# A change to a kernel

A Trainium2 kernel in raw Bass. Each change is traced through the code before it is run; then its result is given, and at the end why.

## The inputs

The reference program's inputs, by name, type and shape:

~~~text
L0_attn_resid_pre: float32 [4, 1024, 256]
L0_attn_W_Q: float32 [16, 256, 128]
L0_attn_W_K: float32 [16, 256, 128]
L0_attn_W_V: float32 [16, 256, 128]
L0_attn_W_O: float32 [16, 128, 256]
L0_attn_b_Q: float32 [16, 128]
L0_attn_b_K: float32 [16, 128]
L0_attn_b_V: float32 [16, 128]
L0_attn_b_O: float32 [256]
L0_ffn_wq_gate: int32 [704, 256]
L0_ffn_s_gate: float32 [704]
L0_ffn_wq_up: int32 [704, 256]
L0_ffn_s_up: float32 [704]
L0_ffn_wq_down: int32 [256, 704]
L0_ffn_s_down: float32 [256]
~~~

## The kernel

This version passes the check below. Parts that the changes do not touch are left out, as marked.

~~~python
from contextlib import ExitStack
import concourse.bass as bass
from concourse import mybir
ALU = mybir.AluOpType
ACT = mybir.ActivationFunctionType
AX_X = mybir.AxisListType.X
F32 = mybir.dt.float32
F32R = mybir.dt.float32r
BF16 = mybir.dt.bfloat16
I32 = mybir.dt.int32
P = 128
BATCH, SEQ, DM = 4, 1024, 256
HEADS, DH = 16, 128
HID = 704
TILES = SEQ // P
KD = DM // P
PAIRS = HEADS // 2
ITER_HEADS = 4
ITERS = HEADS // ITER_HEADS
SLOTS = ITER_HEADS * TILES
HALF = SEQ // 2
HT = -(-HID // P)
HT_AT = [min(P * t, HID - P) for t in range(HT)]
EPS_LN = 1e-5
EPS_ATTN = 1e-6
# ... lines 26 to 29 left out
W_CHUNK = WO_W
# ... lines 31 to 33 left out
BIAS_W = 2 * DH + 4
FIRST_SLOT = 5
CHUNKS = [-(-(i + 1) // 4) for i in range(TILES)]
# ... lines 37 to 39 left out
ITER_PAIRS = SLOTS // 2
ITER_PJ = 4 * ITER_HEADS
# ... lines 42 to 44 left out
SCORE_RING, TP_RING, RAW_RING, VRAW_RING, GU_RING, ACC_RING, Y_RING = 2, 2, 2, 1, 2, 4, 1
WS_RING, FW_RING = 2, 4
E_RING = 4
def chunks_until(tile):
    return (tile // TILES) * HEAD_CHUNKS + CHUNKS_BEFORE[tile % TILES] + CHUNKS[tile % TILES]
def tile_chunks(tile):
    blocks = tile % TILES + 1
    at = chunks_until(tile) - CHUNKS[tile % TILES]
    return [(at + c, 4 * c, min(4, blocks - 4 * c)) for c in range(CHUNKS[tile % TILES])]
def pj_at(slot, last):
    if slot < 0 or slot % TILES >= 4 or (last and slot >= SLOTS - TILES):
        return None
    head = slot // TILES + 1
    return 4 * head + slot % TILES, head, slot % TILES
def vp_at(slot, last):
    if slot < 0 or slot % TILES not in (4, 6) or (last and slot >= SLOTS // 2):
        return None
    head = slot // TILES
    pair, unit = head // 2 + 1, 2 * (head % 2) + (slot % TILES - 4) // 2
    return 4 * pair + unit, pair, unit
def build(nc, x, w_attn, biases, bo, rope_cos, rope_sin, mask, w_gu, w_dn, s_gu, s_dn, ident, out):
    with ExitStack() as ctx:
# ... lines 67 to 70 left out
        def sem(name):
            return ctx.enter_context(nc.semaphore(name))
        xt = sb("xt", [P, 2, KD, SEQ], F32R)
        acc = sb("acc", [P, TILES, DM])
        cos_t = sb("cos_t", [P, SEQ])
        sin_t = sb("sin_t", [P, SEQ])
        wqkv = sb("wqkv", [P, 2, 2, KD, 3, 2 * DH], F32R)
# ... lines 78 to 82 left out
        raw = sb("raw", [P, RAW_RING, HALF])
        swp = sb("swp", [P, RAW_RING, HALF])
        w_stage = sb("w_stage", [P, WS_RING, W_CHUNK])
        vraw = sb("vraw", [P, 2, 2 * DH])
        e_sb = sb("e_sb", [P, E_RING, SEQ])
        sg = sb("sg", [P, E_RING, SEQ], BF16)
        bias_sb = sb("bias_sb", [P, 2, BIAS_W])
        bo_sb = sb("bo_sb", [P, DM])
        sdn_sb = sb("sdn_sb", [P, DM])
        sgu_sb = sb("sgu_sb", [P, 2, HT])
        mask_sb = sb("mask_sb", [P, P], BF16)
# ... lines 94 to 96 left out
        row_sum = sb("row_sum", [P, 2 * TILES])
        den = sb("den", [P, 2 * TILES])
        rinv = sb("rinv", [P, 2 * TILES])
# ... lines 100 to 102 left out
        xn = e_sb[:, :, :].rearrange("p a n -> p (a n)")[:, 0:TILES * DM].rearrange("p (t d) -> p t d", d=DM)
# ... lines 104 to 110 left out
        fw = [(w_gu[:, HID * j:HID * (j + 1)], [gu_hl[q][:, j // 2, j % 2, :] for q in range(2)]) for j in range(2 * KD)]
# ... lines 112 to 115 left out
        sc = ps("sc", [P, SCORE_RING, SEQ])
        tp = ps("tp", [P, TP_RING, 512])
        zp = ps("zp", [P, 512])
        mb = ps("mb", [P, 512])
        const_in = sem("const_in")
        passed = sem("passed")
        ws_in = [sem(f"ws_in{k}") for k in range(WS_RING)]
        ws_hi = sem("ws_hi")
# ... lines 124 to 129 stand in the diff
        ln_var = sem("ln_var")
        ln_std = sem("ln_std")
        ln_rstd = sem("ln_rstd")
        xn_ready = sem("xn_ready")
        lt_ready = sem("lt_ready")
        lt_hi = sem("lt_hi")
        lt_lo = sem("lt_lo")
# ... lines 137 to 144 stand in the diff
        vp_ready = sem("vp_ready")
        vraw_ready = sem("vraw_ready")
        v_hi = sem("v_hi")
        v_lo = sem("v_lo")
        score_ready = sem("score_ready")
        sign_ready = sem("sign_ready")
        sign_masked = sem("sign_masked")
        abs_ready = sem("abs_ready")
        negmax_ready = sem("negmax_ready")
        exp_ready = sem("exp_ready")
        w_ready = sem("w_ready")
        sum_done = sem("sum_done")
# ... lines 157 to 162 left out
        den_ready = sem("den_ready")
        rinv_ready = sem("rinv_ready")
# ... lines 165 to 167 left out
        fw_in = [sem(f"fw_in{k}") for k in range(FW_RING)]
# ... lines 169 to 172 left out
        h_ready = sem("h_ready")
        h_hi = sem("h_hi")
        h_lo = sem("h_lo")
        dn_ready = sem("dn_ready")
        y_scaled = sem("y_scaled")
        y_done = sem("y_done")
        y_out = sem("y_out")
        CONSTS = 7
        def w_target(ring, chunk, part):
            if chunk == W_CHUNKS - 1:
                return wo[:, ring, part].rearrange("p h n -> p (h n)")
            return wqkv[:, ring, part].rearrange("p k m n -> p (k m n)")[:, W_CHUNK * chunk:W_CHUNK * (chunk + 1)]
# ... lines 185 to 194 stand in the diff
        @block.sync
        def _(sp):
            for dst, src in ((id_sb[:, :], ident), (cos_t[:, :], rope_cos), (sin_t[:, :], rope_sin),
                             (bo_sb[:, :], bo),
                             (sdn_sb[:, :], s_dn), (sgu_sb[:, :, :], s_gu), (mask_sb[:, :], mask)):
                sp.dma_start(dst, src).then_inc(const_in, 16)
            def load_weights(n, m, chunk, ring):
                at, size = W_CHUNK * chunk, W_CHUNK
                sp.wait_ge(ws_lo, n + 1)
                src = w_attn[m:m + 1, :, at:at + size] if isinstance(m, int) else w_attn[bass.ds(m, 1), :, at:at + size]
                take_waits(sp)
                sp.dma_start(w_stage[:, ring, :], src.rearrange("a p n -> (a p) n")).then_inc(ws_in[ring], 16)
# ... lines 207 to 213 stand in the diff
                    load_weights(W_CHUNKS * m + chunk, m, chunk, chunk % WS_RING)
            def swap(n, c):
                sp.wait_ge(raw_ready, n + 1)
                sp.wait_ge(qk_lo, n + 1)
                r = c % RAW_RING
                for h in range(2):
                    sp.dma_start(swp[64 * h:64 * h + 64, r, :], raw[64 - 64 * h:128 - 64 * h, r, :])\
                        .then_inc(swap_in[r], 16)
            def slot(s, it, g, last):
# ... lines 223 to 226 left out
                if ws and not (last and s + 2 > LAST_SLOT):
                    k, chunk = ws
                    m = k if last else g * 2 + k + 2
                    if chunk == 0:
                        sp.wait_ge(raw_ready, it * ITER_PJ + 4 * (2 * k + 2))
                        take_waits(sp)
                        load_biases(m, k % 2)
                    load_weights(it * ITER_WS + W_CHUNKS * (k + 2) + chunk, m, chunk, chunk % WS_RING)
            with sp.Fori(0, BATCH) as b:
                for c in range(4):
                    swap(b * 64 + c, c)
                for s in range(FIRST_SLOT):
                    slot(s, b * ITERS, None, False)
                with sp.Fori(0, ITERS - 1) as g:
                    for s in range(FIRST_SLOT, FIRST_SLOT + SLOTS):
                        slot(s, b * ITERS + g, g, False)
                for s in range(FIRST_SLOT, LAST_SLOT + 1):
# ... lines 244 to 250 stand in the diff
                for n in range(FW_RING, len(fw)):
# ... lines 252 to 257 stand in the diff
                    sp.dma_start(out[bass.ds(b, 1), HALF * c:HALF * (c + 1), :].rearrange("a (t p) d -> p (a t) d", p=P),
# ... lines 259 to 268 stand in the diff
                for n, (a, c) in enumerate(((0, 0), (0, 1), (1, 0))):
                    last = nc.tensor.matmul(dst, stat[a], mov[c], start=start and n == 0, stop=stop and n == 2,
                                            skip_group_check=not check)
                return last
            bank_user = [None]
# ... lines 274 to 293 stand in the diff
            def scores(tile, it):
                head, i = tile // TILES, tile % TILES
                if i in (0, 4):
                    pe.wait_ge(qk_lo, it * ITER_PJ + 4 * head + i // 2 + 2 + RAW_RING)
                pe.wait_ge(negmax_ready, it * SLOTS + tile + 1)
                keys = P * (i + 1)
                for c in range(-(-keys // 512)):
# ... lines 301 to 305 left out
            def transposes(tile, it):
                i = tile % TILES
                order = [i] + list(range(i)) if i % 2 else list(range(i + 1))
                pe.wait_ge(w_ready, it * SLOTS + tile + 1)
# ... lines 310 to 316 left out
            def weigh_values(pr, it):
                head, p = pr // 4, pr % 4
                pe.wait_ge(wt_lo, it * ITER_CHUNKS + chunks_until(2 * pr + 1) + TP_RING)
                if p == 0 and head % 2 == 0:
                    pe.wait_ge(v_lo, it * ITER_VP + 2 * head + 4 + VRAW_RING)
                pe.wait_ge(acc_done, it * ITER_PAIRS + pr + ACC_RING)
# ... lines 323 to 327 left out
            def project_out(pr, it):
                head = pr // 4
                pe.wait_ge(z_lo, it * ITER_PAIRS + pr + 1)
                if pr % 8 == 0:
                    pe.wait_ge(ws_lo, it * ITER_WS + W_CHUNKS * (head // 2 + 1) + WS_RING)
# ... lines 333 to 336 left out
            def slot(s, it, last):
# ... lines 338 to 346 left out
                if pj:
                    n, head, c = pj
                    if c == 0 and head % 2 == 0:
                        pe.wait_ge(ws_lo, it * ITER_WS + W_CHUNKS * (head // 2 + 1) - 1 + WS_RING)
                    project_qk(it * ITER_PJ + n, head // 2 % 2, head % 2, c)
                if vp:
                    n, pair, unit = vp
                    if unit == 0:
                        pe.wait_ge(ws_lo, it * ITER_WS + W_CHUNKS * (pair + 1) - 1 + WS_RING)
                    project_v(it * ITER_VP + n, pair % 2, unit)
            def norm_transposes(ln):
                for n in range(2 * KD):
                    half, k = n // KD, n % KD
                    if k == 0:
                        pe.wait_ge(xn_ready, ln * 2 + half + 1)
                    pe.wait_ge(lt_lo, ln * 4 + n + 1)
                    for j in range(4):
                        last = nc.tensor.transpose(tp[:, n % TP_RING, P * j:P * (j + 1)],
                                                   xn[:, 4 * half + j, P * k:P * (k + 1)], id_sb[:, :])
                    last.then_inc(lt_ready, 1)
            def gate_up(u, b):
                c, h = u // HT, u % HT
                pe.wait_ge(h_ready, b * 2 * HT + u + 1)
                for m in range(2):
                    for k in range(KD):
                        last = product(sc[:, u % 2, 512 * m:512 * (m + 1)],
                                       [gu_hl[q][:, k, m, HT_AT[h]:HT_AT[h] + P] for q in range(2)],
                                       [xt[:, q, k, HALF * c:HALF * (c + 1)] for q in range(2)], k == 0, k == KD - 1)
                last.then_inc(gu_ready, 1)
            def down(u, b):
                c, h = u // HT, u % HT
                rows = slice(P * h - HT_AT[h], P)
                pe.wait_ge(h_lo, b * 2 * HT + u + 1 + GU_RING)
                if h == 0 and c == 1:
                    pe.wait_ge(y_scaled, b * 4 + 2)
                for t in range(4):
                    last = product(tp[:, t // 2, 256 * (t % 2):256 * (t % 2 + 1)],
                                   [h_hl[q][rows, h, P * t:P * (t + 1)] for q in range(2)],
                                   [dn_hl[q][rows, h, :] for q in range(2)],
                                   start=h == 0 and t % 2 == 0, stop=h == HT - 1, check=False)
                if h == HT - 1:
                    last.then_inc(dn_ready, 1)
            pe.wait_ge(const_in, 16 * CONSTS)
            with pe.Fori(0, BATCH) as b:
# ... lines 391 to 402 stand in the diff
                    it = b * ITERS + g
                    bank_user[0] = (vraw_ready, it * ITER_VP + vp_at(FIRST_SLOT - 1, False)[0] + 1)
                    for s in range(FIRST_SLOT, FIRST_SLOT + SLOTS):
                        slot(s, it, False)
                it = b * ITERS + ITERS - 1
                bank_user[0] = (vraw_ready, it * ITER_VP + vp_at(FIRST_SLOT - 1, False)[0] + 1)
                for s in range(FIRST_SLOT, LAST_SLOT + 1):
                    slot(s, it, True)
                norm_transposes(b * 2 + 1)
# ... lines 412 to 437 stand in the diff
                copy(qk[:, ring, c % 2, 0, HALF * (c // 2):HALF * (c // 2 + 1)], swp[:, c % 2, :]).then_inc(qk_hi, 1)
            def v_high(n, ring, unit):
                act.wait_ge(vraw_ready, n + 1)
# ... lines 441 to 446 stand in the diff
                keys = P * (tile % TILES + 1)
# ... lines 448 to 453 stand in the diff
            def wt_high(tile, it):
                i = tile % TILES
                for n, first, count in tile_chunks(tile):
                    at = first + 1 - i % 2
                    act.wait_ge(tp_ready, it * ITER_CHUNKS + n + 1)
                    copy(wt[:, tile // 2 % 2, 0, at:at + count, P * (i % 2):P * (i % 2 + 1)],
                         tp[:, n % TP_RING, 0:P * count].rearrange("p (j n) -> p j n", n=P)).then_inc(wt_hi, 1)
            def slot(s, it, last):
# ... lines 462 to 464 left out
                if pj:
                    n, head, c = pj
                    if c == 0 and head % 2 == 0:
                        act.wait_ge(bias_in[head // 2 % 2], it * 16 + 16 * (head // 4 + 1))
                    raw_out(it * ITER_PJ + n, c, head)
                if not (last and s >= SLOTS):
# ... lines 471 to 476 stand in the diff
                    qk_high(it * ITER_PJ + n, c, head % 2)
                if not (last and s + 2 >= SLOTS):
                    signs(s + 2, it)
                if vp:
                    n, pair, unit = vp
                    v_high(it * ITER_VP + n, pair % 2, unit)
                ws = w_split_at(s)
                if ws:
                    k, chunk = ws
                    if chunk == W_CHUNKS - 1:
                        act.wait_ge(wo_ready, it * ITER_PAIRS + 8 * (k + 1))
                    n = W_CHUNKS * (k + 2) + chunk
                    weights_high(it * ITER_WS + n, it * (ITER_WS // WS_RING) + n // WS_RING + 1, k % 2, chunk, n % WS_RING)
            def ffn_weights_high(n, b):
                act.wait_ge(fw_in[n % FW_RING], b * (16 * len(range(n % FW_RING, len(fw), FW_RING))) + 16 * (n // FW_RING + 1))
# ... lines 492 to 516 stand in the diff
                    slot(s, b * ITERS, False)
                with act.Fori(0, ITERS - 1) as g:
                    for s in range(FIRST_SLOT, FIRST_SLOT + SLOTS):
                        slot(s, b * ITERS + g, False)
                for s in range(FIRST_SLOT, LAST_SLOT + 1):
# ... lines 522 to 528 stand in the diff
                    nc.scalar.activation(raw[:, u % 2, :], sc[:, u % 2, 0:512], ACT.Silu,
                                         scale=sgu_sb[:, 0, u % HT:u % HT + 1]).then_inc(silu_ready, 1)
                silu(0)
# ... lines 532 to 537 stand in the diff
        def _(dve):
            def low(dst, whole, high):
                return nc.vector.tensor_tensor(dst, whole, high.bitcast(F32), ALU.subtract)
            for s, depth in ((negmax_ready, SCORE_RING), (wt_lo, TP_RING), (qk_lo, RAW_RING),
# ... lines 542 to 548 stand in the diff
                take_waits(dve)
                for t in range(TILES):
# ... lines 551 to 556 stand in the diff
                for t in range(TILES):
                    last = nc.vector.tensor_scalar(xn[:, t, :], src[:, t, :], mv[:, t, 0:1], rstd[:, 0, t:t + 1],
# ... lines 559 to 607 stand in the diff
                for j in range(2):
                    row = acc[:, 2 * (pr % 4) + j, :]
                    last = nc.vector.scalar_tensor_tensor(row, zp[:, 256 * j:256 * (j + 1)], rinv[:, at + j:at + j + 1], row,
                                                          ALU.mult, ALU.add)
                last.then_inc(acc_done, 1)
            def z_low(pr, it):
                dve.wait_ge(z_hi, it * ITER_PAIRS + pr + 1)
                low(zt[:, pr % 2, 1, :], zp[:, 0:256], zt[:, pr % 2, 0, :]).then_inc(z_lo, 1)
            def wt_low(tile, it):
                i = tile % TILES
                for n, first, count in tile_chunks(tile):
                    at = first + 1 - i % 2
                    dve.wait_ge(wt_hi, it * ITER_CHUNKS + n + 1)
# ... lines 621 to 644 stand in the diff
                    n, head, c = pj
                    qk_low(it * ITER_PJ + n, c, head % 2)
            def ffn_weights_low(n, b):
                dve.wait_ge(fw_hi, b * len(fw) + n + 1)
# ... lines 649 to 669 stand in the diff
                    for s in range(FIRST_SLOT, FIRST_SLOT + SLOTS):
                        slot(s, b * ITERS + g, False)
                for s in range(FIRST_SLOT, LAST_SLOT + 1):
                    slot(s, b * ITERS + ITERS - 1, True)
# ... lines 674 to 682 stand in the diff
                    nc.vector.scalar_tensor_tensor(swp[:, u % 2, :], sc[:, u % 2, 512:1024], sgu_sb[:, 1, u % HT:u % HT + 1],
                                                   raw[:, u % 2, :], ALU.mult, ALU.mult).then_inc(h_ready, 1)
                def output(c):
                    dve.wait_ge(dn_ready, b * 2 + c + 1)
                    for j in range(2):
                        n = b * 4 + 2 * c + j
                        dve.wait_ge(y_done, n + 1)
                        for k in range(2):
                            last = nc.vector.tensor_tensor(vraw[:, k, :], tp[:, j, 256 * k:256 * (k + 1)], sdn_sb[:, :], ALU.mult)
                        last.then_inc(y_scaled, 1)
                        dve.wait_ge(y_scaled, n + 1)
                        rows = acc[:, 4 * c + 2 * j:4 * c + 2 * j + 2, :]
# ... lines 695 to 703 stand in the diff
            for s, depth in ((rot_done, RAW_RING), (v_lo, VRAW_RING), (h_lo, GU_RING), (ws_lo, WS_RING)):
                pool.sem_inc(s, depth)
            for r in range(2):
                for q in range(2):
                    nc.gpsimd.memset(wt[:, r, q, 0, 0:P].bitcast(F32), 0.0).then_inc(zero_done, 1)
            def weights_low(n, pair_ring, chunk, ring):
                pool.wait_ge(ws_hi, n + 1)
                nc.gpsimd.tensor_tensor(w_target(pair_ring, chunk, 1), w_stage[:, ring, :],
                                        w_target(pair_ring, chunk, 0).bitcast(F32), ALU.subtract).then_inc(ws_lo, 1)
# ... lines 713 to 725 stand in the diff
                at = slice(2 * unit, 2 * unit + 2)
                nc.gpsimd.tensor_tensor(v_sb[:, ring, 1, at, :], vraw[:, :, :], v_sb[:, ring, 0, at, :].bitcast(F32),
                                        ALU.subtract).then_inc(v_lo, 1)
            def weights(tile, it):
                keys = P * (tile % TILES + 1)
                pool.wait_ge(exp_ready, it * SLOTS + tile + 1)
                e = e_sb[:, tile % E_RING, 0:keys]
                nc.gpsimd.tensor_tensor(e, e, sg[:, tile % E_RING, 0:keys], ALU.mult).then_inc(w_ready, 1)
            def slot(s, it, last):
                if not (last and s >= SLOTS):
                    weights(s, it)
# ... lines 737 to 743 stand in the diff
                    n, pair, unit = vp
                    v_low(it * ITER_VP + n, pair % 2, unit)
                ws = w_split_at(s)
                if ws:
# ... lines 748 to 758 stand in the diff
                    for s in range(FIRST_SLOT, FIRST_SLOT + SLOTS):
                        slot(s, b * ITERS + g, False)
                for s in range(FIRST_SLOT, LAST_SLOT + 1):
                    slot(s, b * ITERS + ITERS - 1, True)
                for u in range(2 * HT):
                    pool.wait_ge(h_hi, b * 2 * HT + u + 1)
                    nc.gpsimd.tensor_tensor(h_hl[1][:, u % HT, :], swp[:, u % 2, :], h_hl[0][:, u % HT, :].bitcast(F32),
                                            ALU.subtract).then_inc(h_lo, 1)
def kernel(L0_attn_resid_pre, L0_attn_W_Q, L0_attn_W_K, L0_attn_W_V, L0_attn_W_O, L0_attn_b_Q, L0_attn_b_K, L0_attn_b_V,
# ... lines 768 to 790 left out
    hidden = np.concatenate([np.arange(a, a + P) for a in HT_AT])
# ... lines 792 to 806 left out
~~~

## The check

Each version is built for the chip and then run in the instruction-level simulator with its race detector on. The run must end, and the outputs must be finite and agree with the reference within bounds. A version can fail by a data race, a semaphore race, a deadlock, NaN or inf, wrong values, a read of memory that it has not written, or a refusal by the build. The simulator fills memory that was never written with NaN and refuses most reads of bytes that still belong to an earlier tile.

## Change 1, to the kernel above

~~~diff
--- before.py
+++ after.py
@@ -124,6 +124,7 @@
         ws_lo = sem("ws_lo")
         bias_in = [sem(f"bias_in{k}") for k in range(2)]
         x_in = sem("x_in")
+        acc_in = sem("acc_in")
         acc_init = sem("acc_init")
         ln_stat = sem("ln_stat")
         ln_aggr = sem("ln_aggr")
@@ -137,8 +138,7 @@
         pj_ready = sem("pj_ready")
         raw_ready = sem("raw_ready")
         swap_in = [sem(f"swap_in{k}") for k in range(RAW_RING)]
-        cos_done = sem("cos_done")
-        sin_done = sem("sin_done")
+        parts_done = sem("parts_done")
         rot_done = sem("rot_done")
         qk_hi = sem("qk_hi")
         qk_lo = sem("qk_lo")
@@ -185,10 +185,14 @@
         def w_split_at(slot):
             if slot < FIRST_SLOT:
                 return None
-            for chunk, at in enumerate((8, 10, 12, 20)):
+            for chunk, at in enumerate((8, 9, 15, 20)):
                 if slot >= at and (slot - at) % (2 * TILES) == 0:
                     return (slot - at) // (2 * TILES), chunk
             return None
+        def first_qk_bank(c):
+            return sc[:, c // 2, 512 * (c % 2):512 * (c % 2 + 1)]
+        def first_v_bank(unit):
+            return zp if unit % 2 else mb
         def take_waits(eng):
             eng.sem_inc(passed, 1)
         block = ctx.enter_context(nc.Block())
@@ -207,7 +211,8 @@
             def load_biases(m, ring):
                 src = biases[m:m + 1, :, :] if isinstance(m, int) else biases[bass.ds(m, 1), :, :]
                 sp.dma_start(bias_sb[:, ring, :], src.rearrange("a p n -> (a p) n")).then_inc(bias_in[ring], 16)
-            sp.dma_start(xn, x[0, :, :].rearrange("(t p) d -> p t d", p=P)).then_inc(x_in, 16)
+            for dst, s in ((xn, x_in), (acc[:, :, :], acc_in)):
+                sp.dma_start(dst, x[0, :, :].rearrange("(t p) d -> p t d", p=P)).then_inc(s, 16)
             for m in range(2):
                 load_biases(m, m)
                 for chunk in range(W_CHUNKS):
@@ -244,7 +249,7 @@
                     slot(s, b * ITERS + ITERS - 1, None, True)
                     if s == SLOTS + 1:
                         sp.wait_ge(tp_ready, b * ITERS * ITER_CHUNKS + ITERS * ITER_CHUNKS)
-                        sp.wait_ge(sum_done, b * ITERS * SLOTS + ITERS * SLOTS)
+                        sp.wait_ge(sum_done, b * ITERS * SLOTS + ITERS * SLOTS + E_RING)
                         for n in range(FW_RING):
                             src = fw[n][0]
                             sp.dma_start(fw_stage[n][:, 0:src.shape[1]].bitcast(I32), src).then_inc(fw_in[n], 16)
@@ -252,6 +257,9 @@
                     src = fw[n][0]
                     sp.wait_ge(fw_lo, b * len(fw) + n - FW_RING + 1)
                     sp.dma_start(fw_stage[n % FW_RING][:, 0:src.shape[1]].bitcast(I32), src).then_inc(fw_in[n % FW_RING], 16)
+                x_next = x[bass.ds((b + 1) % BATCH, 1), :, :]
+                sp.wait_ge(lt_ready, b * 8 + 8)
+                sp.dma_start(xn, x_next.rearrange("a (t p) d -> p (a t) d", p=P)).then_inc(x_in, 16)
                 for c in range(2):
                     sp.wait_ge(y_done, b * 4 + 2 * c + 2 + Y_RING)
                     take_waits(sp)
@@ -259,10 +267,10 @@
                                  acc[:, 4 * c:4 * c + 4, :]).then_inc(y_out, 16)
                 sp.wait_ge(y_out, b * 32 + 32)
                 take_waits(sp)
-                sp.dma_start(xn, x[bass.ds((b + 1) % BATCH, 1), :, :].rearrange("a (t p) d -> p (a t) d", p=P))\
-                    .then_inc(x_in, 16)
+                sp.dma_start(acc[:, :, :], x_next.rearrange("a (t p) d -> p (a t) d", p=P)).then_inc(acc_in, 16)
             sp.wait_ge(y_out, 16 * 2 * BATCH)
             sp.wait_ge(x_in, 16 * (BATCH + 1))
+            sp.wait_ge(acc_in, 16 * (BATCH + 1))
         @block.tensor
         def _(pe):
             def product(dst, stat, mov, start=True, stop=True, check=True):
@@ -274,20 +282,24 @@
             def wait_bank():
                 if bank_user[0]:
                     pe.wait_ge(*bank_user[0])
-            def project_qk(n, ring, h, c):
-                wait_bank()
+            def project_qk(n, ring, h, c, bank=None):
+                if bank is None:
+                    wait_bank()
+                    bank = mb[:, :]
                 mat, half = 1 - c % 2, c // 2
                 for k in range(KD):
-                    last = product(mb[:, :], [wqkv[:, ring, q, k, mat, DH * h:DH * (h + 1)] for q in range(2)],
+                    last = product(bank, [wqkv[:, ring, q, k, mat, DH * h:DH * (h + 1)] for q in range(2)],
                                    [xt[:, q, k, HALF * half:HALF * (half + 1)] for q in range(2)], k == 0, k == KD - 1)
                 last.then_inc(pj_ready, 1)
                 bank_user[0] = (raw_ready, n + 1)
-            def project_v(n, ring, unit):
-                wait_bank()
+            def project_v(n, ring, unit, bank=None):
+                if bank is None:
+                    wait_bank()
+                    bank = mb
                 for j in range(2):
                     t = 2 * unit + j
                     for k in range(KD):
-                        last = product(mb[:, 256 * j:256 * (j + 1)], [xt[:, q, k, P * t:P * (t + 1)] for q in range(2)],
+                        last = product(bank[:, 256 * j:256 * (j + 1)], [xt[:, q, k, P * t:P * (t + 1)] for q in range(2)],
                                        [wqkv[:, ring, q, k, 2, :] for q in range(2)], k == 0, k == KD - 1)
                 last.then_inc(vp_ready, 1)
                 bank_user[0] = (vraw_ready, n + 1)
@@ -391,12 +403,19 @@
                 norm_transposes(b * 2)
                 pe.wait_ge(lt_lo, b * 8 + 4 + TP_RING)
                 pe.wait_ge(ws_lo, b * (ITERS * ITER_WS) + W_CHUNKS - 1 + WS_RING)
-                bank_user[0] = None
                 for c in range(4):
-                    project_qk(b * 64 + c, 0, 0, c)
-                    project_v(b * 32 + c, 0, c)
+                    project_qk(b * 64 + c, 0, 0, c, first_qk_bank(c))
+                    if c:
+                        if c > 2:
+                            pe.wait_ge(vraw_ready, b * 32 + c - 2)
+                        project_v(b * 32 + c - 1, 0, c - 1, first_v_bank(c - 1))
+                pe.wait_ge(vraw_ready, b * 32 + 2)
+                project_v(b * 32 + 3, 0, 3, first_v_bank(3))
+                pe.wait_ge(raw_ready, b * 64 + 4)
                 for tile in range(2):
                     scores(tile, b * ITERS)
+                pe.wait_ge(vraw_ready, b * 32 + 4)
+                bank_user[0] = None
                 for s in range(FIRST_SLOT):
                     slot(s, b * ITERS, False)
                 with pe.Fori(0, ITERS - 1) as g:
@@ -412,26 +431,29 @@
                 pe.wait_ge(lt_lo, b * 8 + 8 + TP_RING)
                 pe.wait_ge(fw_lo, b * len(fw) + 2 * KD)
                 gate_up(0, b)
+                gate_up(1, b)
                 pe.wait_ge(fw_lo, b * len(fw) + len(fw))
-                for u in range(1, 2 * HT):
+                for u in range(2, 2 * HT):
                     gate_up(u, b)
-                    down(u - 1, b)
+                    down(u - 2, b)
+                down(2 * HT - 2, b)
                 down(2 * HT - 1, b)
         @block.scalar
         def _(act):
             def copy(dst, src):
                 return nc.scalar.activation(dst, src, ACT.Copy)
+            act.sem_inc(sum_done, E_RING)
             def weights_high(n, loads, pair_ring, chunk, ring):
                 act.wait_ge(ws_in[ring], loads * 16)
                 copy(w_target(pair_ring, chunk, 0), w_stage[:, ring, :]).then_inc(ws_hi, 1)
             for n in range(ITER_WS):
                 weights_high(n, n // WS_RING + 1, n // W_CHUNKS, n % W_CHUNKS, n % WS_RING)
             act.wait_ge(const_in, 16 * CONSTS)
-            def raw_out(n, c, head):
+            def raw_out(n, c, head, bank=None):
                 act.wait_ge(pj_ready, n + 1)
                 act.wait_ge(rot_done, n + 1)
                 at = 2 * DH + 2 * (head % 2) + c % 2
-                nc.scalar.activation(raw[:, c % 2, :], mb[:, :], ACT.Identity,
+                nc.scalar.activation(raw[:, c % 2, :], mb[:, :] if bank is None else bank, ACT.Identity,
                                      bias=bias_sb[:, head // 2 % 2, at:at + 1]).then_inc(raw_ready, 1)
             def qk_high(n, c, ring):
                 act.wait_ge(rot_done, n + 1 + RAW_RING)
@@ -441,6 +463,7 @@
                 copy(v_sb[:, ring, 0, 2 * unit:2 * unit + 2, :], vraw[:, :, :]).then_inc(v_hi, 1)
             def signs(tile, it):
                 keys = P * (tile % TILES + 1)
+                act.wait_ge(sum_done, it * SLOTS + tile + 1)
                 act.wait_ge(score_ready, it * SLOTS + tile + 1)
                 nc.scalar.activation(sg[:, tile % E_RING, 0:keys], sc[:, tile % 2, 0:keys], ACT.Sign).then_inc(sign_ready, 1)
             def exps(tile, it):
@@ -448,6 +471,11 @@
                 act.wait_ge(negmax_ready, it * SLOTS + tile + 1 + SCORE_RING)
                 e = e_sb[:, tile % E_RING, 0:keys]
                 nc.scalar.activation(e, e, ACT.Exp, bias=neg_max[:, tile % TILES:tile % TILES + 1]).then_inc(exp_ready, 1)
+            def sums(tile, it):
+                keys = P * (tile % TILES + 1)
+                act.wait_ge(w_ready, it * SLOTS + tile + 1)
+                nc.scalar.activation(sg[:, tile % E_RING, 0:keys], e_sb[:, tile % E_RING, 0:keys], ACT.Abs,
+                                     accum_out=row_sum[:, tile % 16:tile % 16 + 1]).then_inc(sum_done, 1)
             def z_high(pr, it):
                 act.wait_ge(z_ready, it * ITER_PAIRS + pr + 1)
                 copy(zt[:, pr % 2, 0, :], zp[:, 0:256]).then_inc(z_hi, 1)
@@ -471,6 +499,7 @@
                     exps(s, it)
                 if s >= 1 and not (last and s - 1 >= SLOTS):
                     wt_high(s - 1, it)
+                    sums(s - 1, it)
                 pj, vp = pj_at(s - 3, last), vp_at(s - 2, last)
                 if pj:
                     n, head, c = pj
@@ -492,25 +521,24 @@
                 src, dst = fw[n]
                 nc.scalar.activation(dst[0], fw_stage[n % FW_RING][:, 0:src.shape[1]].bitcast(I32), ACT.Copy,
                                      bias=-ZERO_POINT).then_inc(fw_hi, 1)
-            def norm(ln, b=None):
+            def norm_root(ln):
                 act.wait_ge(ln_var, ln + 1)
                 nc.scalar.activation(rstd[:, 1, :], rstd[:, 0, :], ACT.Sqrt).then_inc(ln_std, 1)
-                if b is not None:
-                    for n in range(FW_RING, len(fw)):
-                        ffn_weights_high(n, b)
+            def norm_high(ln):
                 for n in range(2 * KD):
                     half, k = n // KD, n % KD
                     act.wait_ge(lt_ready, ln * 4 + n + 1)
                     copy(xt[:, 0, k, HALF * half:HALF * (half + 1)], tp[:, n % TP_RING, :]).then_inc(lt_hi, 1)
+            norm_root(0)
             with act.Fori(0, BATCH) as b:
-                norm(b * 2)
+                norm_high(b * 2)
                 act.wait_ge(bias_in[0], b * 64 + 16)
-                for c in range(6):
-                    if c >= 2:
-                        qk_high(b * 64 + c - 2, c - 2, 0)
-                    if c < 4:
-                        raw_out(b * 64 + c, c, 0)
-                        v_high(b * 32 + c, 0, c)
+                raw_out(b * 64, 0, 0, first_qk_bank(0))
+                for c in range(4):
+                    if c < 3:
+                        raw_out(b * 64 + c + 1, c + 1, 0, first_qk_bank(c + 1))
+                    v_high(b * 32 + c, 0, c)
+                    qk_high(b * 64 + c, c, 0)
                 for tile in range(2):
                     signs(tile, b * ITERS)
                 for s in range(FIRST_SLOT):
@@ -522,7 +550,10 @@
                     slot(s, b * ITERS + ITERS - 1, True)
                 for n in range(FW_RING):
                     ffn_weights_high(n, b)
-                norm(b * 2 + 1, b)
+                norm_root(b * 2 + 1)
+                for n in range(FW_RING, len(fw)):
+                    ffn_weights_high(n, b)
+                norm_high(b * 2 + 1)
                 def silu(u):
                     act.wait_ge(gu_ready, b * 2 * HT + u + 1)
                     act.wait_ge(h_ready, b * 2 * HT + u + 1)
@@ -532,6 +563,8 @@
                 for u in range(2 * HT):
                     if u + 1 < 2 * HT:
                         silu(u + 1)
+                    else:
+                        norm_root(b * 2 + 2)
                     act.wait_ge(h_ready, b * 2 * HT + u + 1 + GU_RING)
                     copy(h_hl[0][:, u % HT, :], swp[:, u % 2, :]).then_inc(h_hi, 1)
         @block.vector
@@ -542,7 +575,7 @@
                              (h_ready, GU_RING), (lt_lo, TP_RING), (acc_done, ACC_RING), (y_done, Y_RING)):
                 dve.sem_inc(s, depth)
             dve.wait_ge(const_in, 16 * CONSTS)
-            def norm(ln, src):
+            def norm_stats(ln, src):
                 for t in range(TILES):
                     nc.vector.bn_stats(stats[:, t, :], src[:, t, :]).then_inc(ln_stat, 1)
                 dve.wait_ge(ln_stat, ln * TILES + TILES)
@@ -551,6 +584,7 @@
                     nc.vector.bn_aggr(mv[:, t, :], stats[:, t, :]).then_inc(ln_aggr, 1)
                 dve.wait_ge(ln_aggr, ln * TILES + TILES)
                 nc.vector.tensor_scalar(rstd[:, 0, :], mv[:, :, 1], EPS_LN, None, ALU.add).then_inc(ln_var, 1)
+            def norm_scale(ln, src):
                 dve.wait_ge(ln_std, ln + 1)
                 nc.vector.reciprocal(rstd[:, 0, :], rstd[:, 1, :]).then_inc(ln_rstd, 1)
                 dve.wait_ge(ln_rstd, ln + 1)
@@ -559,49 +593,49 @@
                                                    ALU.subtract, ALU.mult)
                     if t % 4 == 3:
                         last.then_inc(xn_ready, 1)
+            def norm_low(ln):
                 for n in range(2 * KD):
                     half, k = n // KD, n % KD
                     dve.wait_ge(lt_hi, ln * 4 + n + 1)
                     at = slice(HALF * half, HALF * (half + 1))
                     low(xt[:, 1, k, at], tp[:, n % TP_RING, :], xt[:, 0, k, at]).then_inc(lt_lo, 1)
-            def rotate_sin(swaps, c):
+            def rotate_parts(swaps, c):
                 dve.wait_ge(swap_in[c % 2], 32 * swaps)
                 half = c // 2
+                nc.vector.tensor_tensor(raw[:, c % 2, :], raw[:, c % 2, :], cos_t[:, HALF * half:HALF * (half + 1)], ALU.mult)
                 nc.vector.tensor_tensor(swp[:, c % 2, :], swp[:, c % 2, :], sin_t[:, HALF * half:HALF * (half + 1)],
-                                        ALU.mult).then_inc(sin_done, 1)
+                                        ALU.mult).then_inc(parts_done, 1)
             def qk_low(n, c, ring):
                 dve.wait_ge(qk_hi, n + 1)
                 at = slice(HALF * (c // 2), HALF * (c // 2 + 1))
                 low(qk[:, ring, c % 2, 1, at], swp[:, c % 2, :], qk[:, ring, c % 2, 0, at]).then_inc(qk_lo, 1)
-            def v_bias(n, ring):
+            def v_bias(n, ring, bank=None):
                 dve.wait_ge(vp_ready, n + 1)
                 dve.wait_ge(v_lo, n + 1)
                 for j in range(2):
-                    last = nc.vector.tensor_tensor(vraw[:, j, :], mb[:, 256 * j:256 * (j + 1)], bias_sb[:, ring, 0:2 * DH], ALU.add)
+                    last = nc.vector.tensor_tensor(vraw[:, j, :], (mb if bank is None else bank)[:, 256 * j:256 * (j + 1)], bias_sb[:, ring, 0:2 * DH], ALU.add)
                 last.then_inc(vraw_ready, 1)
             def maxima(tile, it):
                 i = tile % TILES
                 n, keys, ring = it * SLOTS + tile, P * (i + 1), tile % E_RING
-                dve.wait_ge(sign_ready, n + 1)
-                diag = sg[:, ring, P * i:keys]
-                nc.vector.tensor_tensor(diag, diag, mask_sb[:, :], ALU.mult).then_inc(sign_masked, 1)
                 dve.wait_ge(sign_masked, n + 1)
                 take_waits(dve)
                 nc.vector.tensor_tensor_reduce(e_sb[:, ring, 0:keys], sc[:, tile % 2, 0:keys], sg[:, ring, 0:keys],
                                                SCORE_SCALE, 0.0, ALU.mult, ALU.max, row_max[:, i:i + 1]).then_inc(abs_ready, 1)
-                dve.wait_ge(abs_ready, n + 1)
+            def negate(tile, it):
+                i = tile % TILES
+                dve.wait_ge(abs_ready, it * SLOTS + tile + 1)
                 nc.vector.tensor_scalar(neg_max[:, i:i + 1], row_max[:, i:i + 1], -1.0, None, ALU.mult).then_inc(negmax_ready, 1)
-            def sums(tile, it):
-                keys = P * (tile % TILES + 1)
-                dve.wait_ge(w_ready, it * SLOTS + tile + 1)
-                nc.vector.tensor_reduce(row_sum[:, tile % 16:tile % 16 + 1], e_sb[:, tile % E_RING, 0:keys], AX_X, ALU.add,
-                                        apply_absolute_value=True).then_inc(sum_done, 1)
+            def denominators(pr, it):
+                at = 2 * pr % 16
+                dve.wait_ge(sum_done, it * SLOTS + 2 * pr + 2 + E_RING)
+                nc.vector.tensor_scalar(den[:, at:at + 2], row_sum[:, at:at + 2], EPS_ATTN, None, ALU.add).then_inc(den_ready, 1)
+            def reciprocals(pr, it):
+                at = 2 * pr % 16
+                dve.wait_ge(den_ready, it * ITER_PAIRS + pr + 1)
+                nc.vector.reciprocal(rinv[:, at:at + 2], den[:, at:at + 2]).then_inc(rinv_ready, 1)
             def accumulate(pr, it):
                 n, at = it * ITER_PAIRS + pr, 2 * pr % 16
-                dve.wait_ge(sum_done, it * SLOTS + 2 * pr + 2)
-                nc.vector.tensor_scalar(den[:, at:at + 2], row_sum[:, at:at + 2], EPS_ATTN, None, ALU.add).then_inc(den_ready, 1)
-                dve.wait_ge(den_ready, n + 1)
-                nc.vector.reciprocal(rinv[:, at:at + 2], den[:, at:at + 2]).then_inc(rinv_ready, 1)
                 dve.wait_ge(rinv_ready, n + 1)
                 dve.wait_ge(wo_ready, n + 1)
                 dve.wait_ge(acc_done, n + 1)
@@ -621,24 +655,30 @@
                     hi, lo = [wt[:, tile // 2 % 2, q, at:at + count, P * (i % 2):P * (i % 2 + 1)] for q in range(2)]
                     low(lo, tp[:, n % TP_RING, 0:P * count].rearrange("p (j n) -> p j n", n=P), hi).then_inc(wt_lo, 1)
             def slot(s, it, last):
-                if s % 2 == 0 and s >= 4 and not (last and s - 4 >= SLOTS):
+                projected_out = s % 2 == 0 and s >= 4 and not (last and s - 4 >= SLOTS)
+                if projected_out:
                     z_low((s - 4) // 2, it)
+                if s % 2 and s >= 5 and not (last and s - 5 >= SLOTS):
+                    accumulate((s - 5) // 2, it)
                 if not (last and s + 1 >= SLOTS):
                     maxima(s + 1, it)
+                if projected_out:
+                    denominators((s - 4) // 2, it)
                 vp = vp_at(s - 1, last)
                 if vp:
                     n, pair, unit = vp
                     if unit == 0:
                         dve.wait_ge(bias_in[pair % 2], it * 16 + 16 * (pair // 2 + 1))
                     v_bias(it * ITER_VP + n, pair % 2)
-                if s % 2 and s >= 5 and not (last and s - 5 >= SLOTS):
-                    accumulate((s - 5) // 2, it)
+                if not (last and s + 1 >= SLOTS):
+                    negate(s + 1, it)
+                if projected_out:
+                    reciprocals((s - 4) // 2, it)
                 pj = pj_at(s - 2, last)
                 if pj:
                     n, head, c = pj
-                    rotate_sin(it * (ITER_PJ // 2) + n // 2 + 1, c)
+                    rotate_parts(it * (ITER_PJ // 2) + n // 2 + 1, c)
                 if s >= 1 and not (last and s - 1 >= SLOTS):
-                    sums(s - 1, it)
                     wt_low(s - 1, it)
                 pj = pj_at(s - 3, last)
                 if pj:
@@ -649,21 +689,25 @@
                 src, dst = fw[n]
                 nc.vector.scalar_tensor_tensor(dst[1], fw_stage[n % FW_RING][:, 0:src.shape[1]].bitcast(I32), ZERO_POINT,
                                                dst[0].bitcast(F32), ALU.subtract, ALU.subtract).then_inc(fw_lo, 1)
+            dve.wait_ge(x_in, 16)
+            norm_stats(0, xn)
+            norm_scale(0, xn)
             with dve.Fori(0, BATCH) as b:
-                dve.wait_ge(x_in, b * 16 + 16)
-                for t in range(TILES):
-                    last = nc.vector.tensor_tensor(acc[:, t, :], xn[:, t, :], bo_sb[:, :], ALU.add)
-                last.then_inc(acc_init, 1)
-                norm(b * 2, xn)
-                dve.wait_ge(acc_init, b + 1)
+                norm_low(b * 2)
                 dve.wait_ge(bias_in[0], b * 64 + 16)
-                v_bias(b * 32, 0)
+                v_bias(b * 32, 0, first_v_bank(0))
                 for c in range(4):
+                    rotate_parts(b * 32 + c // 2 + 1, c)
                     if c < 3:
-                        v_bias(b * 32 + c + 1, 0)
-                    rotate_sin(b * 32 + c // 2 + 1, c)
+                        v_bias(b * 32 + c + 1, 0, first_v_bank(c + 1))
                     qk_low(b * 64 + c, c, 0)
                 maxima(0, b * ITERS)
+                negate(0, b * ITERS)
+                dve.wait_ge(acc_in, b * 16 + 16)
+                for t in range(TILES):
+                    last = nc.vector.tensor_tensor(acc[:, t, :], acc[:, t, :], bo_sb[:, :], ALU.add)
+                last.then_inc(acc_init, 1)
+                dve.wait_ge(acc_init, b + 1)
                 for s in range(FIRST_SLOT):
                     slot(s, b * ITERS, False)
                 with dve.Fori(0, ITERS - 1) as g:
@@ -674,9 +718,11 @@
                 dve.wait_ge(acc_done, b * 64 + 64 + ACC_RING)
                 for n in range(FW_RING):
                     ffn_weights_low(n, b)
-                norm(b * 2 + 1, acc)
+                norm_stats(b * 2 + 1, acc)
+                norm_scale(b * 2 + 1, acc)
                 for n in range(FW_RING, len(fw)):
                     ffn_weights_low(n, b)
+                norm_low(b * 2 + 1)
                 def hidden(u):
                     dve.wait_ge(silu_ready, b * 2 * HT + u + 1)
                     dve.wait_ge(h_lo, b * 2 * HT + u + 1)
@@ -695,9 +741,13 @@
                         nc.vector.tensor_tensor(rows, rows, vraw[:, :, :], ALU.add).then_inc(y_done, 1)
                 for u in range(HT + 2):
                     hidden(u)
+                hidden(HT + 2)
                 output(0)
-                for u in range(HT + 2, 2 * HT):
+                dve.wait_ge(x_in, b * 16 + 32)
+                norm_stats(b * 2 + 2, xn)
+                for u in range(HT + 3, 2 * HT):
                     hidden(u)
+                norm_scale(b * 2 + 2, xn)
                 output(1)
         @block.gpsimd
         def _(pool):
@@ -713,13 +763,13 @@
             for n in range(ITER_WS):
                 weights_low(n, n // W_CHUNKS, n % W_CHUNKS, n % WS_RING)
             pool.wait_ge(const_in, 16 * CONSTS)
-            def rotate_cos(swaps, c):
-                pool.wait_ge(swap_in[c % 2], 32 * swaps)
-                nc.gpsimd.tensor_tensor(raw[:, c % 2, :], raw[:, c % 2, :], cos_t[:, HALF * (c // 2):HALF * (c // 2 + 1)],
-                                        ALU.mult).then_inc(cos_done, 1)
+            def mask_signs(tile, it):
+                i = tile % TILES
+                diag = sg[:, tile % E_RING, P * i:P * (i + 1)]
+                pool.wait_ge(sign_ready, it * SLOTS + tile + 1)
+                nc.gpsimd.tensor_tensor(diag, diag, mask_sb[:, :], ALU.mult).then_inc(sign_masked, 1)
             def rotate_add(n, c):
-                pool.wait_ge(cos_done, n + 1)
-                pool.wait_ge(sin_done, n + 1)
+                pool.wait_ge(parts_done, n + 1)
                 nc.gpsimd.tensor_tensor(swp[:, c % 2, :], swp[:, c % 2, :], raw[:, c % 2, :], ALU.add).then_inc(rot_done, 1)
             def v_low(n, ring, unit):
                 pool.wait_ge(v_hi, n + 1)
@@ -737,7 +787,6 @@
                 pj = pj_at(s - 2, last)
                 if pj:
                     n, head, c = pj
-                    rotate_cos(it * (ITER_PJ // 2) + n // 2 + 1, c)
                     rotate_add(it * ITER_PJ + n, c)
                 vp = vp_at(s - 2, last)
                 if vp:
@@ -748,11 +797,14 @@
                     k, chunk = ws
                     n = W_CHUNKS * (k + 2) + chunk
                     weights_low(it * ITER_WS + n, k % 2, chunk, n % WS_RING)
+                if not (last and s + 2 >= SLOTS):
+                    mask_signs(s + 2, it)
             with pool.Fori(0, BATCH) as b:
                 for c in range(4):
                     v_low(b * 32 + c, 0, c)
-                    rotate_cos(b * 32 + c // 2 + 1, c)
                     rotate_add(b * 64 + c, c)
+                for tile in range(2):
+                    mask_signs(tile, b * ITERS)
                 for s in range(FIRST_SLOT):
                     slot(s, b * ITERS, False)
                 with pool.Fori(0, ITERS - 1) as g:
~~~

### Trace

1. The hunks, in order.
 - Semaphores: `acc_in` and `parts_done` are new; `cos_done` and `sin_done` go.
 - `w_split_at` moves from slots 8, 10, 12, 20 to 8, 9, 15, 20. `first_qk_bank` names the four `sc` banks, and `first_v_bank` alternates `mb` and `zp`.
 - sync: x goes into both `xn` and `acc`. The next x is fetched into `xn` after `lt_ready` 8b+8, and into `acc` after `y_out`. The `sum_done` wait gains `E_RING`.
 - tensor: start-up projections take explicit banks. `gate_up` leads `down` by two.
 - scalar: row sums move here (Abs with `accum_out`). `norm` splits, and `norm_root(b*2+2)` joins the FFN tail.
 - vector: `norm` splits into stats, scale and low. `rotate_parts`, `negate`, `denominators` and `reciprocals` are new. The next batch's stats and scale run inside the FFN.
 - gpsimd: `mask_signs` replaces the cos product.

2. Counts of `x_in` and `acc_in`. `x_in` gets 16 before the loop and 16 per batch, 80 in all, which is 16*(BATCH+1). The vector engine waits for 16, then 16b+32, which is 32 at b=0 and 80 at b=3. `acc_in` also ends at 80, with waits of 16b+16. The `acc` load follows `y_out` 32b+32, so both output stores have read `acc`. The `xn` load follows `lt_ready` 8b+8, so the transposes of norm 2b+1 have read `xn`. These counts agree. This dynamic DMA has a wait and no `take_waits`, unlike the other printed dynamic loads. What the builder makes of that is not in the printed lines, so nothing rests on it.

3. Start-up banks. PE order is qk0, qk1, v0(mb), qk2, v1(zp), qk3, wait `vraw_ready` 1, v2(mb), wait 2, v3(zp). Each reuse of `mb` or `zp` waits for its reader. `scores(0)` follows `raw_ready` 4, so all four `sc` banks have been read. At b=1, were the `sc` banks released by the FFN? `norm_transposes` waits on `xn_ready`, raised by `norm_scale`, which stands after `hidden(11)`. The last `sc` reads are therefore ordered before it.

4. Start-up deadlock? Scalar runs raw0, raw1, v_high0, qk_high0, raw2 and so on. `raw_out(2)` needs `rot_done` 3, which is one real add over the preload of 2. Pool does `v_low(0)`, then `rotate_add(0)`. Vector does `v_bias(0)`, parts 0, then `v_bias(1)`, which needs `v_lo` 2. That comes from `v_low(0)`, fed by `v_high(0)`. Each wait points backwards, so no cycle exists.

5. Sums on ScalarE. At slot s the engine issues `sums(s-1)` before `signs(s+2)`. `signs(s+2)` waits for s+3, which is s-1 real sums plus `E_RING` 4, so tile s-2 is summed and its `sg` slot is free. At s=10, signs(12) needs 13, tiles 0..8. `sums` overwrites `sg` only after `w_ready`, when Pool has read it. `denominators(pr)` waits 2pr+2+4, so tiles 0..2pr+1 are in. The operands are SBUF ones that ScalarE may use.

6. Masking and rotation. `mask_signs(s+2)` on Pool waits for `sign_ready`, and `maxima` waits for `sign_masked`, which Pool now raises. `mask_signs` touches SBUF only, so GpSimd can access its operands. `rotate_parts` issues two vector products and increments on the second. VectorE is strict FIFO, and the swaps that refill `swp` come after `qk_lo`. `accumulate` at odd s follows `reciprocals` of the same pair at s-1. Weight chunk 2 at slot 15 precedes its V use at slot 20. All of these close.

7. FFN order. PE does gate_up(7), down(5), gate_up(8), down(6). down(6) waits `y_scaled` 4b+2 from `output(0)`, which follows `hidden(8)`. That needs gate_up(8) and, for `output(0)` itself, down(5), both already ahead of down(6). `h_lo` 12b+9 less the preload of 2 is seven increments, u=0..6, also reachable. `h_hl` slot u%6 is rewritten after gate_up(u), which follows down(u-3), so down(u-6) is past. No cycle here.

8. `tp` at the batch boundary. Who holds it back between `down(11)` of batch b and the first transpose of batch b+1? The vector tail is now:
 `norm_scale(b * 2 + 2, xn)` then `output(1)`.
 `output(1)` waits for `dn_ready` 2b+2 and reads `tp[:, j, 256 * k:256 * (k + 1)]` for j=0,1, which is both banks. PE ends the batch with `down(2 * HT - 1, b)`. The next loop trip begins directly with `norm_transposes(b * 2)`, which writes `tp[:, n % TP_RING, P * j:P * (j + 1)]`.

9. The waits on those transposes, at b=0 entering b=1, so ln=2.
 - `xn_ready` must reach 5. Norms 0 and 1 give 4, and `norm_scale(2, xn)` adds 2, making 6. It stands before `output(1)`.
 - `lt_ready` is raised, not awaited, by PE here.
 - `lt_lo` must reach ln*4+n+1 = 9 for n=0 and 10 for n=1. The preload is 2 and norms 0 and 1 gave 8, total 10. Both pass at once.
 No `y_scaled` or `y_done` wait stands on PE after `y_scaled` 4b+2, which covers only `output(0)`. Before the change, the norm stood after `output(1)` in the vector stream, and x was fetched after `y_out`. `xn_ready` therefore used to imply that `tp` had been read. The move removed that implication.

10. Could another path order them? The loops are per engine and no printed barrier joins them. `xn` was loaded after `lt_ready` 8b+8, before the outputs, so it adds nothing. `down(11)` raises `dn_ready`; only then may vector read, while PE continues with transposes 0 and 1 into banks 0 and 1. Vector first waits `y_done` too, and its j=1 reads follow a scaling of j=0 and an add. PE writes and VectorE reads of one bank and the same bytes are unordered. The Trainium skill's PSUM page says that such an overlap raises `PSUM_COLLISION` and that the engines must be semaphore-guarded by bank.

11. Weighing. Everything in batch 0 up to its last output closes. The fault is the missing order between `output(1)` reading `tp` and the next batch's `norm_transposes` writing it. It is present on every schedule from b=0 to b=1. A transpose could also overwrite the down sums and spoil values, but the unordered access is what a race detector meets first. The forecast is a data race on the `tp` banks.

Verdict before the run: it fails with a data race (chance of passing: 4 in 100).

### Result

The version failed with a data race.

~~~text
PsumBankConflict: PSUM bank conflict (core 0): PE WRITE(tp) and the earlier DVE READ(tp) both use PSUM bank 4, partitions 0-31, and nothing orders them: the earlier instruction is DVE instruction #1272 and engine PE is only synchronized with DVE instructions through #1266.
Prior Instruction I-7101 : DVE TensorTensor out=[dt.float32@vraw_set+256:[[512, 128], [1, 256]]] in=[dt.float32@tp_set+256:[[1024, 128], [1, 256]], dt.float32@sdn_sb_set:[[256, 128], [1, 256]]] op=AluOpType.mult  update:S[y_scaled]++1
Current Instruction I-537 :  PE Matmult wait:S[lt_lo]>=R[PE_tmp_534] out=[dt.float32@tp_set:[[1024, 128], [1, 128]]] in=[dt.float32@id_sb_set:[[128, 128], [1, 128]], dt.float32@e_sb_set:[[4096, 128], [1, 128]]] start_tensor_calc=True stop_tensor_calc=True is_transpose=True tile_size=(128, 128) tile_position=(0, 0) 
~~~

## Trying a fix

Steps 8 to 10 found this. I-7101, DVE #1272, reads `tp_set:+256` into `vraw_set+256` in `output(1)`; PE's I-537 transpose waits on `lt_lo` and knows DVE only through #1266. PE needs `y_scaled` at 4b before `norm_transposes(b * 2)`, which covers both `tp` banks.

~~~diff
--- before.py
+++ after.py
@@ -401,4 +401,5 @@
             pe.wait_ge(const_in, 16 * CONSTS)
             with pe.Fori(0, BATCH) as b:
+                pe.wait_ge(y_scaled, b * 4)
                 norm_transposes(b * 2)
                 pe.wait_ge(lt_lo, b * 8 + 4 + TP_RING)
~~~

Each batch raises `y_scaled` four times, the last after the final `tp` read, so 4b is exact: 0 at b=0, 4 at b=1. `output(1)` needs only downs that PE issued earlier, so no cycle forms, and the next increment follows this batch's downs. The `sc`, `mb`, `zp` and `vraw` hand-overs at the boundary trace as ordered. The remaining risk is a hidden fault in later batches or in left-out aliases. Chance of passing: 88 in 100.

The patched version passed the check.

The pass confirms that the wait for `y_scaled` at `b * 4` orders every printed `tp` read of `output(1)` before the next trip's transposes, with no deadlock in the simulator; the patched version was not run on a chip. It cures the fault and keeps the change. It gives up any overlap of those transposes with the reads, a little more than needed: bank 0 is free at 4b-1.

## Why change 1 failed

The rule that decides the case is the one that the trace takes from the Trainium skill's PSUM page: two engines that use one bank and quadrant need a semaphore between them. In the kernel before the change, the norm stood behind `output(1)` on the vector queue, so `xn_ready` also said that `tp` had been read. A chip would be harmed where the accesses overlap, with wrong read data, and a transpose that lands first overwrites the down sums.

The trace in hindsight. Steps 8 and 9 decided it, and they hold. Step 6 placed the V use at slot 20, although the PE slot's call that picks it is in left-out lines. Step 10's absence of a barrier between trips rested on printed lines; the message settles that nothing orders the pair. Step 2's doubt over the missing `take_waits` did not come true: the patched version keeps that line as it is and passes.

To carry over. When a producer's work is moved ahead of another block on the same queue to overlap iterations, list what its semaphore used to imply about the block it passed, and check each buffer that block still uses, in PSUM each bank, against the consumer's next accesses.
